# A change to a kernel

A Trainium2 kernel in raw Bass. Each change is traced through the code before it is run; then its result is given, and at the end why.

## The inputs

From the reference program:

~~~python
kernel_name = 'mk_gps_d1_gnn_r8_20bd48'
~~~

The reference program's inputs, by name, type and shape:

~~~text
x: float32 [1250, 768]
src: int32 [41250]
dst: int32 [41250]
edge_type_34: int32 [41250]
L0_gnn_W_rel: float32 [34, 768, 768]
L0_gnn_W_root: float32 [768, 768]
L0_gnn_b_rgcn: float32 [768]
L0_gnn_W_gcn: float32 [768, 768]
L0_gnn_b_gcn: float32 [768]
L0_mix_w_qkv: float32 [768, 768]
L0_mix_temp: float32 [12, 1]
L0_mix_w_out: float32 [768, 768]
L0_mix_b_out: float32 [768]
L0_ffn_g1: float32 [768]
L0_ffn_b1: float32 [768]
L0_ffn_g2: float32 [768]
L0_ffn_b2: float32 [768]
L0_ffn_Wr: float32 [768]
L0_ffn_br: float32 []
L0_ffn_Wq: float32 [768, 768]
L0_ffn_bq: float32 [768]
L0_ffn_Wk: float32 [768, 768]
L0_ffn_bk: float32 [768]
L0_ffn_Wv: float32 [768, 768]
L0_ffn_bv: float32 [768]
L0_ffn_Wo: float32 [768, 768]
L0_ffn_bo: float32 [768]
L0_ffn_Wm: float32 [768, 768]
L0_ffn_bm: float32 [768]
L0_ffn_W1: float32 [768, 384]
L0_ffn_bf1: float32 [384]
L0_ffn_W2: float32 [384, 768]
L0_ffn_bf2: float32 [768]
~~~

## The kernel

This version passes the check below. Parts that the changes do not touch are left out, as marked.

~~~python
from contextlib import ExitStack
import math
import concourse.bass as bass
from concourse import mybir
ALU = mybir.AluOpType
ACT = mybir.ActivationFunctionType
AX = mybir.AxisListType
F32 = mybir.dt.float32
F32R = mybir.dt.float32r
F16 = mybir.dt.float16
I32 = mybir.dt.int32
U32 = mybir.dt.uint32
U16 = mybir.dt.uint16
N, D = 1250, 768
NT, T = 125, 10
KC = D // 128
HALF = D // 2
E = 41250
EC = E // NT
R = 34
NREL = R + 2
EB = 128
G = 2
SBE = EB * G
NSB = 2 * math.ceil((E // SBE + T) / 2)
NSB = 4 * math.ceil(NSB / 4)
NB = NSB * G
PAIRS, PT = NREL // 2, 2 * T
COUNT_PAIRS = math.ceil(NSB / PT)
# ... lines 30 to 36 stand in the diff
FF = 384
FK = FF // 128
EPS = 1e-5
MAGIC = 12582912.0
COLS = [(0, 416), (416, 416), (832, 418)]
SCRATCH = {
    "y": (NREL * N, D),
    "table": (EB * NBP, 4),
    "x1": (N, D),
    "hidden": (N, D),
    "mix": (N, D),
    "hf": (N, D),
    "score": (N,),
    "rank": (N,),
}
class Chain:
    def __init__(self, eng, sem):
        self.eng, self.sem, self.n, self.i, self.per = eng, sem, 0, None, 0
    def __call__(self, ins):
        self.n += 1
        ins.then_inc(self.sem, 1)
        self.wait()
    def wait(self):
        self.eng.wait_ge(self.sem, self.n if self.i is None else self.i * self.per + self.n)
    def enter(self, i, per):
        self.i, self.per, self.start = i, per, self.n
    def leave(self, times):
        assert self.n - self.start == self.per, (self.n - self.start, self.per)
        self.n = self.start + self.per * times
        self.i = None
def build(nc, a, out, scr):
    stack = ExitStack()
    with stack, nc.allow_non_contiguous_dma(reason="bias columns and 1250 scores, a few KB"):
        _build(nc, a, out, scr, stack)
def _build(nc, a, out, scr, top):
    def allocate(ctx, **where):
        def sb(name, shape, dt=F32):
            return ctx.enter_context(nc.sbuf_tensor(name, shape, dt, **where))
        return sb
    live = []
    def sem(name):
        live.append(nc.alloc_semaphore(name=name))
        return live[-1]
    def recycle():
        nc.clear_and_free_semaphores(live)
        live.clear()
        nc.all_engine_barrier()
    def sems(name, n):
        return [sem(f"{name}{i}") for i in range(n)]
    psum = top.enter_context(nc.psum_tensor("psum", [128, 8, 512], F32))
    def wide(slot, rows=NT, w=HALF):
        return psum[0:rows, 2 * slot:2 * slot + 2, 0:w]
# ... lines 89 to 95 left out
    identh = sb0("identh", [128, 128], F16)
    ones = sb0("ones", [128, 128])
    iota16 = sb0("iota16", [128, N], F16)
    dinv = sb0("dinv", [NT, T])
    prefix = sb0("prefix", [NT, NT])
    def stats(dve, link, src, tmp, mv, t):
        for h in range(2):
            ins = nc.vector.bn_stats(tmp[:, t, h * 6:h * 6 + 6], src[:, t, h * HALF:(h + 1) * HALF])
            link(ins)
# ... lines 105 to 109 left out
    def rows_mm(slot, ah, al, wh, wl, cols, kc=KC):
        last = None
        for k in range(kc):
            for h in range(2):
                last = split_mm(psum[0:cols.stop - cols.start, 2 * slot + h, 0:HALF], ah[:, k, cols], al[:, k, cols],
                                wh[:, k, h * HALF:(h + 1) * HALF], wl[:, k, h * HALF:(h + 1) * HALF],
                                k == 0, k == kc - 1)
        return last
    def polish(link, r, v, tmp):
        link(nc.vector.tensor_tensor(tmp, r, r, ALU.mult))
        link(nc.vector.tensor_tensor(tmp, tmp, v, ALU.mult))
        link(nc.vector.tensor_scalar(tmp, tmp, -0.5, 1.5, ALU.mult, ALU.add))
        link(nc.vector.tensor_tensor(r, r, tmp, ALU.mult))
    def norm_block(tag, src_dram, xs, then, sink=None):
        with ExitStack() as ctx:
# ... lines 125 to 128 left out
            ld, st, sq, ch, co = (sem(tag + n) for n in ("loaded", "stats", "sqrt", "chain", "const"))
            block = ctx.enter_context(nc.Block())
            @block.sync
            def _(sp):
                if src_dram is not None:
                    sp.dma_start(xs[:, :, :], tiled(src_dram)).then_inc(ld, 16)
            @block.gpsimd
            def _(pool):
                if tag == "ln_x":
                    nc.gpsimd.memset(ident[:, :], 0.0).then_inc(co, 1)
                    nc.gpsimd.memset(identh[:, :], 0.0).then_inc(co, 1)
                    nc.gpsimd.memset(ones[:, :], 1.0).then_inc(co, 1)
                    pool.iota(iota16[:, :], pattern=[[1, N]], base=0, channel_multiplier=0,
                              allow_small_or_imprecise_dtypes=True).then_inc(co, 1)
                    pool.wait_ge(co, 4)
                    for m in (ident, identh):
# ... lines 145 to 153 left out
            def _(dve):
                link = Chain(dve, ch)
                if src_dram is not None:
                    dve.wait_ge(ld, 16)
# ... lines 158 to 165 left out
    def transpose_block(tag, xs, ah, al):
        with ExitStack() as ctx:
            tr, hi, lo = (sem(tag + n) for n in ("transposed", "high", "low"))
# ... lines 169 to 183 left out
            def _(act):
                for t in range(T):
                    act.wait_ge(tr, t + 1)
                    for h in range(2):
                        nc.scalar.activation(part(ah, t)[:, h], src(t)[:, h], ACT.Copy).then_inc(hi, 1)
            @block.vector
            def _(dve):
                for t in range(T):
                    dve.wait_ge(hi, 2 * t + 2)
                    for h in range(2):
                        nc.vector.tensor_tensor(part(al, t)[:, h], src(t)[:, h], part(ah, t)[:, h].bitcast(F32),
                                                ALU.subtract).then_inc(lo, 1)
    def rows_block(tag, ah, al, weights, sink, kc=KC, loads=(), stores=()):
        with ExitStack() as ctx:
# ... lines 198 to 200 left out
            ld, hi, lo, mm, ev, ch, xt = (sem(tag + n) for n in ("loaded", "high", "low", "product", "taken", "chain", "extra"))
            block = ctx.enter_context(nc.Block())
            J = len(weights)
            @block.sync
            def _(sp):
                for j, w in enumerate(weights):
                    if j:
                        sp.wait_ge(lo, j)
                    sp.dma_start(raw[:, :, :], chunked(w)).then_inc(ld, 16)
                for to, src in loads:
                    sp.dma_start(to, src).then_inc(xt, 16)
                for n, (to, src) in enumerate(stores):
                    sp.wait_ge(ev, T * (len(weights) - 1) + n + 1)
# ... lines 214 to 216 left out
            def _(act):
                for j in range(J):
                    act.wait_ge(ld, 16 * (j + 1))
                    if j:
                        act.wait_ge(mm, T * j)
                    nc.scalar.activation(wh[:, :, :], raw[:, :, :], ACT.Copy).then_inc(hi, 1)
            @block.vector
            def _(dve):
                link = Chain(dve, ch)
                if loads:
                    dve.wait_ge(xt, 16 * len(loads))
                for j in range(J):
                    dve.wait_ge(hi, j + 1)
                    nc.vector.tensor_tensor(wl[:, :, :], raw[:, :, :], wh[:, :, :].bitcast(F32),
                                            ALU.subtract).then_inc(lo, 1)
                    for t in range(T):
                        dve.wait_ge(mm, T * j + t + 1)
                        sink(dve, link, j, t, wide(t % 4)).then_inc(ev, 1)
            @block.tensor
            def _(pe):
                for j in range(J):
                    pe.wait_ge(lo, j + 1)
                    for t in range(T):
# ... lines 240 to 244 left out
                        rows_mm(t % 4, ah, al, wh, wl, slice(t * NT, (t + 1) * NT), kc).then_inc(mm, 1)
    tab, tab_rows = scr["table"], scr["table"].rearrange("(q b) f -> q b f", q=EB)
# ... lines 247 to 250 left out
    tile_of = sbg("tile_of", [1, NSBP], I32)
    records = sbg("records", [EB, max(EC * 5, NBP * 4)])
    rec = records[0:NT, 0:EC * 5].rearrange("p (c f) -> p c f", f=5)
    table = records[:, 0:NBP * 4].rearrange("p (b f) -> p b f", f=4)
    ct = sbg("ct", [NT, T, N], U16)
    cnt = sbg("cnt", [R, N + 2])
# ... lines 257 to 259 left out
    with ExitStack() as ctx:
        xs = allocate(ctx)("xs", [NT, T, D])
        norm_block("ln_x", a["x"], xs, lambda dve, link, t, m, r: link(
            nc.vector.tensor_scalar(xs[:, t, :], xs[:, t, :], m, r, ALU.subtract, ALU.mult)))
        transpose_block("tr_x", xs, ath, atl)
    def order_block():
        with ExitStack() as ctx:
# ... lines 267 to 270 left out
            hot, inc = sb("hot", [NT, T, EC]), sb("inc", [NT, T, EC])
# ... lines 272 to 274 left out
            sbi, sbt = sb("sbi", [1, NSBP]), sb("sbt", [1, NSBP])
            fill = sb("fill", [128, NBP, 4])
            ld, ch, co, tt, px, fl, pr = (sem("ord_" + n) for n in ("loaded", "chain", "const", "total", "prefix", "fill", "prepared"))
            block = ctx.enter_context(nc.Block())
            @block.sync
            def _(sp):
                for f, name in enumerate(("dst", "src", "edge_type_34")):
                    sp.dma_start(raw[:, f, :], a[name].rearrange("(p c) -> p c", p=NT)).then_inc(ld, 16)
                sp.wait_ge(pr, 1)
                sp.dma_start(tab_rows, fill[:, :, :]).then_inc(fl, 16)
                sp.wait_ge(fl, 16)
            @block.gpsimd
            def _(pool):
                pool.iota(sbi[:, :], pattern=[[1, NSBP]], base=0, channel_multiplier=0,
# ... lines 289 to 295 left out
            def _(dve):
                link = Chain(dve, ch)
# ... lines 298 to 301 left out
                dve.wait_ge(ld, 48)
# ... lines 303 to 308 left out
                for k in range(T):
                    link(nc.vector.tensor_scalar(hot[:, k, :], tid[:, :], float(k), None, ALU.is_equal))
                    link(nc.vector.tensor_tensor_scan(inc[:, k, :], one[:, :], hot[:, k, :], 0.0, ALU.mult, ALU.add))
                nc.vector.tensor_copy(total[:, :], inc[:, :, EC - 1]).then_inc(tt, 1)
                link(nc.vector.scalar_tensor_tensor(rec[:, :, 0].bitcast(U32), typ, float(N), src, ALU.mult, ALU.add))
                link(nc.vector.tensor_copy(rec[:, :, 1], src))
                link(nc.vector.scalar_tensor_tensor(rec[:, :, 2], tid[:, :], -float(NT), dst, ALU.mult, ALU.add))
# ... lines 316 to 319 left out
                link(nc.vector.tensor_scalar(nb[:, :], both[:, 1, :], 1.0 / SBE, (SBE - 1.0) / SBE - 0.5 + 0.5 / SBE,
                                             ALU.mult, ALU.add))
                link(nc.vector.tensor_scalar(nb[:, :], nb[:, :], MAGIC, None, ALU.add))
                link(nc.vector.tensor_scalar(nb[:, :], nb[:, :], MAGIC, None, ALU.subtract))
                link(nc.vector.tensor_tensor_scan(cum[:, :], one[:, 0:T], nb[:, :], 0.0, ALU.mult, ALU.add))
                link(nc.vector.tensor_tensor(first[:, :], cum[:, :], nb[:, :], ALU.subtract))
                link(nc.vector.tensor_scalar(off[:, :], first[:, :], float(SBE), -1.0, ALU.mult, ALU.add))
                link(nc.vector.tensor_tensor(off[:, :], off[:, :], both[:, 0, :], ALU.add))
                for k in range(T):
                    dest = pos if k == 0 else tmp
                    link(nc.vector.scalar_tensor_tensor(dest[:, :], inc[:, k, :], off[:, k:k + 1], hot[:, k, :], ALU.add, ALU.mult))
                    if k:
                        link(nc.vector.tensor_tensor(pos[:, :], pos[:, :], tmp[:, :], ALU.add))
                link(nc.vector.tensor_scalar(tmp[:, :], pos[:, :], 1.0 / EB, -0.5 + 0.5 / EB, ALU.mult, ALU.add))
                link(nc.vector.tensor_scalar(tmp[:, :], tmp[:, :], MAGIC, None, ALU.add))
                link(nc.vector.tensor_scalar(tmp[:, :], tmp[:, :], MAGIC, None, ALU.subtract))
                link(nc.vector.scalar_tensor_tensor(pos[:, :], tmp[:, :], -float(EB), pos[:, :], ALU.mult, ALU.add))
                link(nc.vector.scalar_tensor_tensor(rec[:, :, 4].bitcast(U32), pos[:, :], float(NBP), tmp[:, :], ALU.mult, ALU.add))
# ... lines 338 to 340 left out
                link(nc.vector.tensor_copy(tile_of[:, :], sbt[:, :]))
    order_block()
    def relation_block():
        with ExitStack() as ctx:
# ... lines 345 to 350 left out
            cur = [sb(f"c_cur{s}", [EB, G, 4]) for s in range(2)]
            src = [sb(f"c_src{s}", [EB, G, N], F16) for s in range(2)]
            dst = [sb(f"c_dst{s}", [EB, G, NT], F16) for s in range(2)]
            rel = [sb(f"c_rel{s}", [EB, G, R], F16) for s in range(2)]
            deg, tmp = sb("deg", [NT, T]), sb("c_tmp", [NT, T])
            ld, hi, lo, mm, ev = (sem("rel_" + n) for n in ("loaded", "high", "low", "product", "taken"))
            yst, sct, cp = sems("y_stored", 2), sems("scattered", 2), sem("record_copied")
            tl, ch, hot, cm, fl, dg, sq = (sem("cnt_" + n) for n in (
                "table_loaded", "chain", "onehot", "product", "added", "degree", "sqrt"))
            block = ctx.enter_context(nc.Block())
            weights = a["L0_gnn_W_rel"].rearrange("r (k p) n -> r p k n", p=128)
# ... lines 362 to 365 left out
            def _(sp):
                sp.dma_start(raw[:, :, :], weights[0]).then_inc(ld, 16)
                sp.wait_ge(lo, 1)
                sp.dma_start(raw[:, :, :], weights[1]).then_inc(ld, 16)
                def pair(p, row, following):
                    for s in range(2):
# ... lines 372 to 375 left out
                        if following is not None:
                            sp.wait_ge(lo, p * 2 + s + 2)
                            sp.dma_start(raw[:, :, :], following(s)).then_inc(ld, 16)
                def pairs(p0, p1):
                    with sp.Fori(p0, p1) as p:
                        pair(p, lambda n: yv[bass.ds(p * PT + n, 1)].rearrange("a p d -> (a p) d"),
                             lambda s: weights[bass.ds(p * 2 + s + 2, 1)].rearrange("a p k n -> (a p) k n"))
# ... lines 383 to 385 left out
                sp.dma_start(table[:, :, :], tab_rows).then_inc(tl, 16)
# ... lines 387 to 393 left out
            def _(act):
                act.wait_ge(ld, 16)
                nc.scalar.activation(wh[0][:, :, :], raw[:, :, :], ACT.Copy).then_inc(hi, 1)
                def pair(p, last):
                    for n in range(PT):
                        s, t = n // T, n % T
                        act.wait_ge(mm, p * PT + n + 1 + DONE)
                        if n >= 2 or not isinstance(p, int) or p:
                            act.wait_ge(yst[n % 2], p * (PT // 2 * 16) + (n // 2) * 16)
                        nc.scalar.activation(halves(ys[n % 2][:, :]), wide(n % 2), ACT.Copy).then_inc(ev, 1)
                        if t == 0 and not (last and s == 1):
                            act.wait_ge(ld, p * 32 + s * 16 + 32)
                            nc.scalar.activation(wh[1 - s][:, :, :], raw[:, :, :], ACT.Copy).then_inc(hi, 1)
                        if last and n == T:
                            act.wait_ge(ch, NSBP + DEGREES)
                            nc.scalar.activation(dinv[:, :], deg[:, :], ACT.Sqrt).then_inc(sq, 1)
                pair(0, False)
                with act.Fori(1, PAIRS - 1) as p:
# ... lines 412 to 414 left out
            def _(dve):
                def low(s):
                    return nc.vector.tensor_tensor(wl[s][:, :, :], raw[:, :, :], wh[s][:, :, :].bitcast(F32), ALU.subtract)
                link = Chain(dve, ch)
# ... lines 419 to 421 left out
                link(nc.vector.memset(cnt[:, :], 0.0))
                with dve.Fori(0, COUNT_FROM) as p:
# ... lines 424 to 426 left out
                def onehots(s, c):
                    link(nc.vector.tensor_copy(cur[s][:, :, :], table[:, bass.ds(c * G, G), :]))
                    for g in range(G):
                        nc.vector.tensor_scalar(src[s][:, g, :], iota16[:, :], cur[s][:, g, 1:2], None, ALU.is_equal)
                        nc.vector.tensor_scalar(dst[s][:, g, :], iota16[:, 0:NT], cur[s][:, g, 2:3], None, ALU.is_equal)
                        ins = nc.vector.tensor_scalar(rel[s][:, g, :], iota16[:, 0:R], cur[s][:, g, 3:4], None, ALU.is_equal)
                    ins.then_inc(hot, 1)
                def add(c):
                    v = dve.value_load(tile_of[0:1, bass.ds(c, 1)], min_val=0, max_val=T - 1)
                    d = bass.ds(v * NT, NT)
                    dve.wait_ge(cm, c + 1)
                    a8 = ct[:, 0:8, d].rearrange("p (a b) n -> p a b n", a=2)
                    nc.vector.tensor_tensor(a8, a8, psum[0:NT, 4:6, 0:4 * NT].rearrange("p a (b n) -> p a b n", b=4), ALU.add)
                    nc.vector.tensor_tensor(ct[:, 8:10, d], ct[:, 8:10, d],
                                            psum[0:NT, 6, 0:2 * NT].rearrange("p (b n) -> p b n", b=2), ALU.add)
                    nc.vector.tensor_tensor(cnt[:, d], cnt[:, d], psum[0:R, 6, 2 * NT:3 * NT], ALU.add).then_inc(fl, 1)
                    dve.wait_ge(fl, c + 2)
                dve.wait_ge(tl, 16)
                onehots(0, 0)
                with dve.Fori(0, COUNT_PAIRS) as q:
                    link.enter(q, PT)
# ... lines 448 to 453 left out
                    link.leave(COUNT_PAIRS)
# ... lines 455 to 461 left out
                link(nc.vector.tensor_scalar(cnt[:, :], cnt[:, :], 1.0, None, ALU.max))
                link(nc.vector.reciprocal(cnt[:, :], cnt[:, :]))
            @block.tensor
            def _(pe):
                pe.sem_inc(mm, DONE)
                pe.sem_inc(ev, FREE)
                pe.sem_inc(fl, 1)
                def count(s, c):
                    pe.wait_ge(hot, c + 1)
                    pe.wait_ge(fl, c + 1)
                    for g in range(G):
                        for i in range(T):
                            nc.tensor.matmul(psum[0:NT, 4 + i // 4, (i % 4) * NT:(i % 4 + 1) * NT],
                                             src[s][:, g, i * NT:(i + 1) * NT], dst[s][:, g, :],
                                             start=(g == 0 and i % 4 == 0), stop=(g == G - 1), skip_group_check=True)
                        last = nc.tensor.matmul(psum[0:R, 6, 2 * NT:3 * NT], rel[s][:, g, :], dst[s][:, g, :],
                                                start=False, stop=(g == G - 1), skip_group_check=True)
                    last.then_inc(cm, 1)
                def pair(p, c=None, degrees=False):
                    for n in range(PT):
                        s, t = n // T, n % T
                        if t == 0:
                            pe.wait_ge(lo, p * 2 + s + 1)
                        pe.wait_ge(ev, p * PT + n - 1 + FREE)
                        rows_mm(n % 2, ath, atl, wh[s], wl[s], slice(t * NT, (t + 1) * NT)).then_inc(mm, 1)
                        if c is not None:
                            count(n % 2, c * PT + n)
                        if degrees and n == 1:
                            pe.wait_ge(fl, COUNT_PAIRS * PT + 1)
                            for i in range(T):
                                last = nc.tensor.matmul(psum[0:NT, 7, i:i + 1], cnt[:, i * NT:(i + 1) * NT], ones[0:R, 0:1],
                                                        start=True, stop=True)
                            last.then_inc(dg, 1)
                with pe.Fori(0, COUNT_FROM) as p:
                    pair(p)
                with pe.Fori(0, COUNT_PAIRS) as q:
                    pair(q + COUNT_FROM, q)
                pair(PAIRS - 1, degrees=True)
            @block.gpsimd
            def _(pool):
                def scatter(c, s, first):
                    if not first:
                        pool.wait_ge(sct[s], c * 16)
                    nc.gpsimd.tensor_copy(rcur[s][:, :].bitcast(U32),
                                          rec[:, bass.ds(c * 2 + s, 1), :].rearrange("p a f -> p (a f)").bitcast(U32)).then_inc(cp, 1)
                    pool.wait_ge(cp, c * 2 + s + 1)
                    pool.nop(nofuse=True)
                    pool.indirect_dma_start(out=tab, out_offset=bass.IndirectOffsetOnAxis(rcur[s][:, 4:5].bitcast(U32), 0),
                                            in_=rcur[s][:, 0:4], in_offset=None).then_inc(sct[s], 16)
                scatter(0, 0, True)
                scatter(0, 1, True)
                with pool.Fori(1, EC // 2) as c:
                    scatter(c, 0, False)
                    scatter(c, 1, False)
                for s in range(2):
                    pool.wait_ge(sct[s], 16 * (EC // 2))
    relation_block()
    xform.close()
    room = [allocate(top, side="right")(f"room{i}", [128, T * D]) for i in range(1)]
    acc = room[0][0:NT, :].rearrange("p (t d) -> p t d", t=T)
    def gather_block():
# ... lines 523 to 542 stand in the diff
                sp.dma_start(bias[:, :], spread(a["L0_gnn_b_rgcn"], NT)).then_inc(ld, 16)
            @block.gpsimd
            def _(pool):
                def fetch(i, s, first):
                    if not first:
                        pool.wait_ge(mm, (i - 1) * (SL // G) + s // G + 1)
                    nc.gpsimd.tensor_copy(row[s][:, :], table[:, bass.ds(i * SL + s, 1), 0:1].rearrange("p a f -> p (a f)").bitcast(U32)).then_inc(cp, 1)
                    pool.wait_ge(cp, i * SL + s + 1)
                    pool.nop(nofuse=True)
                    pool.indirect_dma_start(out=yg[s][:, :], out_offset=None, in_=y,
                                            in_offset=bass.IndirectOffsetOnAxis(row[s][:, :], 0)).then_inc(gl[s], 16)
                for s in range(SL):
                    fetch(0, s, True)
                with pool.Fori(1, NB // SL) as i:
                    for s in range(SL):
# ... lines 558 to 575 stand in the diff
                    for g in range(G):
                        for part in range(2):
# ... lines 578 to 644 stand in the diff
    with ExitStack() as ctx:
        sb = allocate(ctx)
        hh, hl = sb("h1_high", [128, KC, N], F32R), sb("h1_low", [128, KC, N], F32R)
        transpose_block("tr_h1", acc, hh, hl)
        rows_block("gcn_", hh, hl, [a["L0_gnn_W_gcn"]], lambda dve, link, j, t, rows: nc.vector.tensor_scalar(
            halves(acc[:, t, :]), rows, dinv[:, t:t + 1], None, ALU.mult))
    room.append(allocate(top, side="right")("room1", [128, T * D]))
    gn = room[1][0:NT, :].rearrange("p (t d) -> p t d", t=T)
    def propagate_block():
        with ExitStack() as ctx:
            sb = allocate(ctx)
            ctf = sb("ctf", [NT, T, N])
            bias = sb("p_bias", [NT, D])
            ld, ch, rd, mm, ev = (sem("prop_" + n) for n in ("loaded", "chain", "ready", "product", "taken"))
            block = ctx.enter_context(nc.Block())
            @block.sync
            def _(sp):
                sp.dma_start(bias[:, :], spread(a["L0_gnn_b_gcn"], NT)).then_inc(ld, 16)
            @block.tensor
            def _(pe):
                for t in range(T):
                    pe.wait_ge(rd, t + 1)
                    if t >= 4:
                        pe.wait_ge(ev, t - 3)
                    for i in range(T):
                        for h in range(2):
                            last = nc.tensor.matmul(psum[0:NT, 2 * (t % 4) + h, 0:HALF], ctf[:, i, t * NT:(t + 1) * NT],
                                                    acc[:, i, h * HALF:(h + 1) * HALF], start=(i == 0), stop=(i == T - 1))
                    last.then_inc(mm, 1)
            @block.vector
            def _(dve):
                link = Chain(dve, ch)
                for t in range(T):
                    cols = slice(t * NT, (t + 1) * NT)
                    link(nc.vector.tensor_copy(ctf[:, :, cols], ct[:, :, cols]))
                    nc.vector.tensor_tensor(ctf[:, t, cols], ctf[:, t, cols], ident[0:NT, 0:NT], ALU.add).then_inc(rd, 1)
                dve.wait_ge(ld, 16)
                for t in range(T):
                    dve.wait_ge(mm, t + 1)
                    nc.vector.scalar_tensor_tensor(halves(gn[:, t, :]), wide(t % 4), dinv[:, t:t + 1], halves(bias[:, :]),
                                                   ALU.mult, ALU.add).then_inc(ev, 1)
    propagate_block()
    recycle()
    graph.close()
    w = acc
    def mix_block():
        with ExitStack() as ctx:
            sb = allocate(ctx)
            w2 = sb("w2", [NT, T, D])
# ... lines 694 to 698 left out
            ld, ch, sq, cs, nr, tr, ex, bk, dt = (sem("mix_" + n) for n in (
                "loaded", "chain", "squared", "column_sums", "norms", "transposed", "exp", "back", "dots"))
            lc, pc, dd = sem("mix_logits_done"), sem("mix_pi_done"), sem("mix_dots_in")
            block = ctx.enter_context(nc.Block())
            def per_head(ap):
                return ap.unsqueeze(2).broadcast_to([NT, H, DH])
# ... lines 705 to 707 left out
            def _(sp):
                sp.dma_start(w[:, :, :], tiled(y[(R + 1) * N:(R + 2) * N, :])).then_inc(ld, 16)
                sp.dma_start(temp[:, :], spread(a["L0_mix_temp"].rearrange("h a -> (h a)"), NT)).then_inc(ld, 16)
            @block.tensor
            def _(pe):
                for t in range(T):
                    pe.wait_ge(sq, t + 1)
                    for h in range(2):
                        last = nc.tensor.matmul(psum[0:NT, h, 0:HALF], ones[0:NT, 0:NT], w2[:, t, h * HALF:(h + 1) * HALF],
# ... lines 717 to 727 left out
                for t in range(T):
                    pe.wait_ge(dd, t + 1)
                    for h in range(2):
                        last = nc.tensor.matmul(psum[0:NT, h, 0:HALF], ones[0:NT, 0:NT], w2[:, t, h * HALF:(h + 1) * HALF],
# ... lines 732 to 734 left out
            def _(act):
# ... lines 736 to 738 left out
                nc.scalar.activation(lt[:, :], lt[:, :], ACT.Exp, bias=mx[:, :], accum_out=sm[:, :]).then_inc(nr, 1)
            @block.vector
            def _(dve):
                link = Chain(dve, ch)
                dve.wait_ge(ld, 32)
                for t in range(T):
                    nc.vector.tensor_tensor(w2[:, t, :], w[:, t, :], w[:, t, :], ALU.mult).then_inc(sq, 1)
# ... lines 746 to 749 left out
                for t in range(T):
                    x = tmp[t % 2]
                    link(nc.vector.tensor_tensor(x[:, :], w[:, t, :], scale[:, :], ALU.mult))
                    link(nc.vector.tensor_tensor(x[:, :], x[:, :], x[:, :], ALU.mult))
                    link(nc.vector.tensor_reduce(lg[:, t, :], by_head(x[:, :]), AX.X, ALU.add))
                    nc.vector.tensor_tensor(lg[:, t, :], lg[:, t, :], temp[:, :], ALU.mult).then_inc(lc, 1)
# ... lines 756 to 759 left out
                nc.vector.tensor_scalar(mx[:, :], mx[:, :], -1.0, None, ALU.mult).then_inc(ex, 1)
                dve.wait_ge(nr, 2)
                link(nc.vector.reciprocal(sm[:, :], sm[:, :]))
                link(nc.vector.tensor_scalar(lt[:, :], lt[:, :], sm[:, :], None, ALU.mult))
# ... lines 764 to 766 left out
                nc.vector.tensor_scalar(pt[:, :], lt[:, :], sp2[:, :], None, ALU.mult).then_inc(pc, 1)
# ... lines 768 to 770 left out
                for t in range(T):
                    nc.vector.tensor_tensor(by_head(w2[:, t, :]), by_head(w2[:, t, :]), per_head(pn[:, t, :]), ALU.mult).then_inc(dd, 1)
                    link(nc.vector.tensor_tensor(by_head(w[:, t, :]), by_head(w[:, t, :]), per_head(pi[:, t, :]), ALU.mult))
# ... lines 774 to 776 left out
                link(nc.vector.tensor_scalar(scale[:, :], scale[:, :], -1.0, None, ALU.mult))
                for t in range(T):
                    link(nc.vector.tensor_tensor(w[:, t, :], w[:, t, :], scale[:, :], ALU.mult))
    mix_block()
    with ExitStack() as ctx:
        sb = allocate(ctx)
        hh, hl = sb("mix_high", [128, KC, N], F32R), sb("mix_low", [128, KC, N], F32R)
        transpose_block("tr_mix", w, hh, hl)
        bias = sb("o_bias", [NT, D])
        def sink(dve, link, j, t, rows):
            g = halves(gn[:, t, :])
            link(nc.vector.tensor_tensor(g, g, rows, ALU.add))
            link(nc.vector.tensor_tensor(gn[:, t, :], gn[:, t, :], bias[:, :], ALU.add))
            return nc.vector.tensor_tensor(gn[:, t, :], gn[:, t, :], w[:, t, :], ALU.add)
        rows_block("wout_", hh, hl, [a["L0_mix_w_out"]], sink,
                   loads=[(bias[:, :], spread(a["L0_mix_b_out"], NT)), (w[:, :, :], tiled(a["x"]))],
                   stores=[(scr["x1"][t * NT:(t + 1) * NT, :], gn[:, t, :]) for t in range(T)])
    nrm = gn
    norm_block("ln_h", None, nrm, lambda dve, link, t, m, r: link(
        nc.vector.tensor_scalar(nrm[:, t, :], nrm[:, t, :], m, r, ALU.subtract, ALU.mult)))
    def affine_norm(tag, xs, g, b, store):
        with ExitStack() as ctx:
            sb = allocate(ctx)
            gain, shift = sb(tag + "gain", [NT, D]), sb(tag + "shift", [NT, D])
            gl, st = sem(tag + "gain_loaded"), sem(tag + "stored")
# ... lines 802 to 810 left out
            def then(dve, link, t, m, r):
                link(nc.vector.tensor_scalar(xs[:, t, :], xs[:, t, :], m, r, ALU.subtract, ALU.mult))
                link(nc.vector.tensor_tensor(xs[:, t, :], xs[:, t, :], gain[:, :], ALU.mult))
# ... lines 814 to 823 left out
    def route_block():
        with ExitStack() as ctx:
# ... lines 826 to 833 left out
            sel = sb("sel", [NT, T, TOP])
            nselt = sb("nselt", [128, KC, TOP])
            total, pt, ptb = sb("r_total", [128, 1]), sb("r_pt", [128, KC]), sb("r_ptb", [128, KC, NT])
            ld, ldw, co, ch, zs, ex, sc, sd, rk, rd = (sem("rt_" + n) for n in (
                "loaded", "weights_loaded", "const", "chain", "z", "exp", "scores", "score_rows", "ranks", "rank_rows"))
            po, pd, sl, ns, nd, qd, pw = (sem("rt_" + n) for n in (
                "pooled", "pooled_ready", "selector", "selected", "selected_ready", "queries", "pooled_w"))
            qe = sem("rt_queries_taken")
# ... lines 842 to 844 left out
            def _(sp):
                sp.dma_start(wr[:, :], spread(a["L0_ffn_Wr"], NT)).then_inc(ld, 16)
                sp.dma_start(br[:, :], spread(a["L0_ffn_br"], NT)).then_inc(ld, 16)
                sp.dma_start(bq[:, :], a["L0_ffn_bq"].rearrange("(k p) -> p k", p=128)).then_inc(ld, 16)
# ... lines 849 to 869 left out
            def _(pe):
# ... lines 871 to 880 left out
                for k in range(KC):
                    for h in range(2):
                        last = nc.tensor.matmul(psum[0:NT, 2 + h, 0:HALF], ptb[:, k, :], wm[:, k, h * HALF:(h + 1) * HALF],
                                                start=(k == 0), stop=(k == KC - 1))
                last.then_inc(pw, 1)
                pe.wait_ge(sl, T)
                for k in range(KC):
                    if k >= 2:
                        pe.wait_ge(nd, k - 1)
                    for t in range(T):
                        last = nc.tensor.matmul(psum[:, 4 + k % 2, 0:TOP], nrm[:, t, k * 128:(k + 1) * 128], sel[:, t, :],
# ... lines 892 to 902 left out
            def _(dve):
                link = Chain(dve, ch)
                dve.wait_ge(ld, 48)
                dve.wait_ge(co, 3)
                for t in range(T):
                    link(nc.vector.scalar_tensor_tensor(junk[:, 0:D], nrm[:, t, :], 1.0, wr[:, :], ALU.mult, ALU.mult, accum_out=z[:, t:t + 1]))
# ... lines 909 to 915 left out
                link(nc.vector.tensor_scalar(pt[:, :], psum[:, 0, 0:KC], total[:, :], None, ALU.mult))
                nc.vector.tensor_copy(ptb[:, :, :], pt[:, :].unsqueeze(2).broadcast_to([128, KC, NT])).then_inc(pd, 1)
                dve.wait_ge(sd, 32)
                for t in range(T):
                    link(nc.vector.tensor_scalar(junk[:, :], srow[:, :], score[:, t:t + 1], None, ALU.is_lt, ALU.add, accum_out=rank[:, t:t + 1]))
                    link(nc.vector.tensor_scalar(junk2[:, :], iota[:, :], idx[:, t:t + 1], None, ALU.is_lt))
                    link(nc.vector.scalar_tensor_tensor(junk[:, :], srow[:, :], score[:, t:t + 1], junk2[:, :], ALU.is_equal, ALU.mult, accum_out=ties[:, t:t + 1]))
# ... lines 923 to 925 left out
                for t in range(T):
                    nc.vector.tensor_scalar(sel[:, t, :], iota[:, 0:TOP], rank[:, t:t + 1], None, ALU.is_equal).then_inc(sl, 1)
# ... lines 928 to 933 left out
                for i in range(2):
                    link(nc.vector.tensor_scalar(selt[:, i, :], rrow[:, :], iotaj[:, i:i + 1], None, ALU.is_equal))
# ... lines 936 to 939 left out
    def cols_block(tag, ah, al, weight, oc, bias_dram, sink, kc=KC):
        with ExitStack() as ctx:
# ... lines 942 to 944 left out
            bias = sb(tag + "bias", [128, oc])
            ld, hi, lo, mm, ev = (sem(tag + n) for n in ("loaded", "high", "low", "product", "taken"))
            block = ctx.enter_context(nc.Block())
            @block.sync
            def _(sp):
                sp.dma_start(raw[:, :, :], chunked(weight)).then_inc(ld, 16)
                sp.dma_start(bias[:, :], bias_dram.rearrange("(k p) -> p k", p=128)).then_inc(ld, 16)
            @block.scalar
            def _(act):
                act.wait_ge(ld, 32)
                nc.scalar.activation(wh[:, :, :], raw[:, :, :], ACT.Copy).then_inc(hi, 1)
                for n in range(oc * 3):
                    o, c = n // 3, n % 3
                    act.wait_ge(mm, n + 1)
                    sink(o, slice(COLS[c][0], COLS[c][0] + COLS[c][1]), psum[:, n % 8, 0:COLS[c][1]], bias[:, o:o + 1]).then_inc(ev, 1)
            @block.vector
            def _(dve):
                dve.wait_ge(hi, 1)
                nc.vector.tensor_tensor(wl[:, :, :], raw[:, :, :], wh[:, :, :].bitcast(F32), ALU.subtract).then_inc(lo, 1)
            @block.tensor
            def _(pe):
                pe.wait_ge(lo, 1)
                for n in range(oc * 3):
                    o, (c0, cn) = n // 3, COLS[n % 3]
                    if n >= 8:
                        pe.wait_ge(ev, n - 7)
                    for k in range(kc):
                        f = slice(o * 128, (o + 1) * 128)
                        last = split_mm(psum[:, n % 8, 0:cn], wh[:, k, f], wl[:, k, f],
                                        ah[:, k, c0:c0 + cn], al[:, k, c0:c0 + cn], k == 0, k == kc - 1)
                    last.then_inc(mm, 1)
    v = acc
    kt = room[1][:, 0:KC * N].rearrange("p (k n) -> p k n", k=KC)
    with ExitStack() as ctx:
        sb = allocate(ctx)
        hh, hl = sb("n_high", [128, KC, N], F32R), sb("n_low", [128, KC, N], F32R)
        transpose_block("tr_n", nrm, hh, hl)
        bias = sb("mv_bias", [NT, D])
        def mix_sink(dve, link, j, t, rows):
            link(nc.vector.tensor_tensor(halves(acc[:, t, :]), rows, halves(bias[:, :]), ALU.add))
            link(nc.vector.scalar_tensor_tensor(acc[:, t, :], pooled_w[:, :], score[:, t:t + 1], acc[:, t, :], ALU.mult, ALU.add))
            return nc.vector.tensor_scalar(acc[:, t, :], acc[:, t, :], unrouted[:, t:t + 1], None, ALU.mult)
        rows_block("wm_", hh, hl, [a["L0_ffn_Wm"]], mix_sink, loads=[(bias[:, :], spread(a["L0_ffn_bm"], NT))],
                   stores=[(scr["mix"][t * NT:(t + 1) * NT, :], acc[:, t, :]) for t in range(T)])
        rows_block("wv_", hh, hl, [a["L0_ffn_Wv"]],
                   lambda dve, link, j, t, rows: nc.vector.tensor_tensor(halves(v[:, t, :]), rows, halves(bias[:, :]), ALU.add),
                   loads=[(bias[:, :], spread(a["L0_ffn_bv"], NT))])
        cols_block("wk_", hh, hl, a["L0_ffn_Wk"], KC, a["L0_ffn_bk"],
                   lambda o, cols, got, b: nc.scalar.activation(kt[:, o, cols], got, ACT.Identity, bias=b))
    ctxs = sbk("ctxs", [TH, 2, D])
    def attention_block():
        with ExitStack() as ctx:
# ... lines 997 to 1000 left out
            qk, mxs, ex, tr, tc, pv, cx, ch = (sem("att_" + n) for n in (
                "scores", "max", "exp", "transposed", "copied", "context", "context_taken", "chain"))
# ... lines 1003 to 1006 left out
            def _(pe):
                def scores(u):
# ... lines 1009 to 1013 left out
                    for c, (c0, cn) in enumerate(COLS):
                        last = nc.tensor.matmul(psum[0:TH, 3 * s + c, 0:cn], qt[rows, h // 2, i * TH:(i + 1) * TH],
                                                kt[rows, h // 2, c0:c0 + cn], start=True, stop=True)
# ... lines 1017 to 1038 left out
            def _(act):
                for u in range(U):
# ... lines 1041 to 1044 left out
                    nc.scalar.activation(p[s][:, 0:832].rearrange("p (a n) -> p a n", a=2), psum[0:TH, 3 * s:3 * s + 2, 0:416], ACT.Exp,
                                         bias=nm[:, s, 0:1], scale=0.125, accum_out=sm[:, s, 0:1]).then_inc(ex, 1)
                    nc.scalar.activation(p[s][:, 832:N], psum[0:TH, 3 * s + 2, 0:418], ACT.Exp,
                                         bias=nm[:, s, 0:1], scale=0.125, accum_out=sm[:, s, 1:2]).then_inc(ex, 1)
            @block.vector
            def _(dve):
                link = Chain(dve, ch)
                def maximum(u):
# ... lines 1053 to 1057 left out
                    nc.vector.tensor_scalar(nm[:, s, 0:1], mx[:, s, 0:1], -0.125, None, ALU.mult).then_inc(mxs, 1)
                maximum(0)
                for u in range(U):
# ... lines 1061 to 1072 left out
                    nc.vector.tensor_scalar(ctxs[:, i, h * DH:(h + 1) * DH], psum[0:TH, 3 * s + 2, 440:440 + DH], rs[:, s, 0:1],
                                            None, ALU.mult).then_inc(cx, 1)
    attention_block()
    hf, mixed = gn, acc
    def merge_block():
        with ExitStack() as ctx:
# ... lines 1079 to 1081 left out
            ld, ldh, tr, tc, om, oe, mm, ev, ch, st = (sem("mg_" + n) for n in (
                "loaded", "rows_loaded", "transposed", "copied", "out_product", "out_taken", "merged", "taken", "chain", "stored"))
            block = ctx.enter_context(nc.Block())
            @block.sync
            def _(sp):
                sp.dma_start(wo[:, :, :], chunked(a["L0_ffn_Wo"])).then_inc(ld, 16)
                sp.dma_start(bo[:, :], spread(a["L0_ffn_bo"], TH)).then_inc(ld, 16)
# ... lines 1089 to 1091 left out
            def _(pe):
# ... lines 1093 to 1098 left out
                pe.wait_ge(ld, 32)
# ... lines 1100 to 1106 left out
                for t in range(T):
# ... lines 1108 to 1113 left out
                    last.then_inc(mm, 1)
            @block.vector
            def _(dve):
# ... lines 1117 to 1120 left out
                dve.wait_ge(ld, 32)
# ... lines 1122 to 1124 left out
                for t in range(T):
                    link(nc.vector.tensor_tensor(hf[:, t, :], hf[:, t, :], mixed[:, t, :], ALU.add))
                    dve.wait_ge(mm, t + 1)
# ... lines 1128 to 1131 left out
    with ExitStack() as ctx:
        sb = allocate(ctx)
# ... lines 1134 to 1141 left out
        with ExitStack() as c2:
            hi = sem("f_hi")
            block = c2.enter_context(nc.Block())
            @block.scalar
            def _(act):
                for k in range(FK):
                    nc.scalar.activation(fh[:, k, :], f[:, k, :], ACT.Copy).then_inc(hi, 1)
# ... lines 1149 to 1153 left out
        bias = sb("f2_bias", [NT, D])
# ... lines 1155 to 1183 left out
~~~

## The check

Each version is built for the chip and then run in the instruction-level simulator with its race detector on. The run must end, and the outputs must be finite and agree with the reference within bounds. A version can fail by a data race, a semaphore race, a deadlock, NaN or inf, wrong values, a read of memory that it has not written, or a refusal by the build. The simulator fills memory that was never written with NaN and refuses most reads of bytes that still belong to an earlier tile.

## Change 1, to the kernel above

~~~diff
--- before.py
+++ after.py
@@ -30,7 +30,7 @@
 NSBP = COUNT_PAIRS * PT + 1
 NBP = NSBP * G
 COUNT_FROM = PAIRS - 1 - COUNT_PAIRS
-assert NSBP >= NSB + 2
+assert NSBP >= NSB + 3
 H, DH = 12, 64
 TOP = int(round(0.15 * N))
 TH = TOP // 2
@@ -523,20 +523,24 @@
         with ExitStack() as ctx:
             sb = allocate(ctx)
             SL = 4 * G
+            PIECES = 8
             yg = [sb(f"yg{s}", [EB, D]) for s in range(SL)]
             row = [sb(f"row{s}", [EB, 1], U32) for s in range(SL)]
-            cur = [sb(f"g_cur{s}", [EB, G, 4]) for s in range(2)]
-            rel = [sb(f"g_rel{s}", [EB, G, R], F16) for s in range(2)]
+            cur = [sb(f"g_cur{s}", [EB, G, 4]) for s in range(4)]
+            rel = sb("g_rel", [EB, NBP, R], F16)
             relt = [sb(f"g_relt{s}", [R, G, EB], F32R) for s in range(2)]
             parts = sb("inv_parts", [R, 2, N + 2], F32R)
             inv = [sb(f"g_inv{s}", [R, 2, NT + 1], F32R) for s in range(2)]
-            sel = [sb(f"g_sel{s}", [EB, G, NT]) for s in range(2)]
+            sel = [sb(f"g_sel{s}", [EB, G, NT]) for s in range(4)]
             bias = sb("g_bias", [NT, D])
             iota32 = sb("iota32", [EB, NT])
             gl = sems("rows_gathered", SL)
-            cp, ld, ch, hot, trn, rt, vv, sl, mm, fl = (sem("gat_" + n) for n in (
-                "row_copied", "loaded", "chain", "onehot", "transposed", "relation_rows", "weights", "selector", "product", "added"))
+            cp, ld, ch, hot, ip, trn, rt, vv, sl, mm, fl = (sem("gat_" + n) for n in (
+                "row_copied", "loaded", "chain", "onehot", "inverse_parts", "transposed", "relation_rows", "weights",
+                "selector", "product", "added"))
             block = ctx.enter_context(nc.Block())
+            LAST = NSB + 2
+            cuts = [min(NBP, round(NBP * i / PIECES)) for i in range(PIECES + 1)]
             @block.sync
             def _(sp):
                 sp.dma_start(acc[:, :, :], tiled(y[R * N:(R + 1) * N, :])).then_inc(ld, 16)
@@ -558,18 +562,22 @@
                         fetch(i, s, False)
             @block.scalar
             def _(act):
-                with act.Fori(0, NSB // 2 + 1) as p:
+                act.wait_ge(ip, 1)
+                with act.Fori(0, LAST // 2) as p:
                     for s in range(2):
-                        act.wait_ge(trn, p * 2 + s + 1)
+                        n = p * 2 + s
+                        v = act.value_load(tile_of[0:1, bass.ds(n, 1)], min_val=0, max_val=T - 1)
+                        act.wait_ge(trn, n + 1)
+                        nc.scalar.activation(inv[s][:, :, :], parts[:, :, bass.ds(v * NT, NT + 1)].bitcast(F32), ACT.Copy)
                         nc.scalar.activation(relt[s][:, :, :], psum[0:R, 4 + s, 0:G * EB].rearrange("p (g e) -> p g e", g=G),
                                              ACT.Copy).then_inc(rt, 1)
             @block.tensor
             def _(pe):
                 pe.sem_inc(fl, 2)
                 def transposes(s, n):
-                    pe.wait_ge(hot, n + 1)
                     for g in range(G):
-                        last = nc.tensor.matmul(psum[0:R, 4 + s, g * EB:(g + 1) * EB], rel[s][:, g, :], identh[:, :], start=True, stop=True)
+                        last = nc.tensor.matmul(psum[0:R, 4 + s, g * EB:(g + 1) * EB], rel[:, bass.ds(n * G + g, 1), :].rearrange("p a r -> p (a r)"),
+                                                identh[:, :], start=True, stop=True)
                     last.then_inc(trn, 1)
                 def weights(s, n):
                     pe.wait_ge(rt, n + 1)
@@ -578,67 +586,66 @@
                             last = nc.tensor.matmul(psum[:, 6 + s, g * EB:g * EB + NT + 1], relt[s][:, g, :], inv[s][:, part, :],
                                                     start=(part == 0), stop=(part == 1))
                     last.then_inc(vv, 1)
-                def sums(p, q, s, n):
+                def sums(p, q, n):
+                    s = q % 2
                     pe.wait_ge(sl, n + 1)
                     pe.wait_ge(fl, n + 1)
                     for g in range(G):
                         slot = G * q + g
                         pe.wait_ge(gl[slot], p * 16 + 16)
                         for h in range(2):
-                            last = nc.tensor.matmul(psum[0:NT, 2 * s + h, 0:HALF], sel[s][:, g, :], yg[slot][:, h * HALF:(h + 1) * HALF],
+                            last = nc.tensor.matmul(psum[0:NT, 2 * s + h, 0:HALF], sel[q][:, g, :], yg[slot][:, h * HALF:(h + 1) * HALF],
                                                     start=(g == 0), stop=(g == G - 1))
                     last.then_inc(mm, 1)
+                pe.wait_ge(hot, 1)
                 transposes(0, 0)
                 transposes(1, 1)
                 weights(0, 0)
+                transposes(0, 2)
+                weights(1, 1)
+                pe.wait_ge(hot, PIECES)
                 with pe.Fori(0, NSB // 4) as p:
                     for q in range(4):
-                        transposes(q % 2, p * 4 + q + 2)
-                        weights(1 - q % 2, p * 4 + q + 1)
-                        sums(p, q, q % 2, p * 4 + q)
+                        n = p * 4 + q
+                        transposes((q + 1) % 2, n + 3)
+                        pe.wait_ge(sl, n + 1)
+                        weights(q % 2, n + 2)
+                        sums(p, q, n)
             @block.vector
             def _(dve):
                 link = Chain(dve, ch)
-                dve.wait_ge(ld, 32)
+                link(nc.vector.tensor_copy(parts[:, 0, :], cnt[:, :]))
+                nc.vector.tensor_tensor(parts[:, 1, :], cnt[:, :], parts[:, 0, :].bitcast(F32), ALU.subtract).then_inc(ip, 1)
+                for c0, c1 in zip(cuts, cuts[1:]):
+                    nc.vector.tensor_tensor(rel[:, c0:c1, :], table[:, c0:c1, 3:4].broadcast_to([EB, c1 - c0, R]),
+                                            iota16[:, 0:R].unsqueeze(1).broadcast_to([EB, c1 - c0, R]), ALU.is_equal).then_inc(hot, 1)
                 link(nc.vector.tensor_copy(iota32[:, :], iota16[:, 0:NT]))
-                link(nc.vector.tensor_copy(parts[:, 0, :], cnt[:, :]))
-                link(nc.vector.tensor_tensor(parts[:, 1, :], cnt[:, :], parts[:, 0, :].bitcast(F32), ALU.subtract))
-                for t in range(T):
-                    link(nc.vector.tensor_tensor(acc[:, t, :], acc[:, t, :], bias[:, :], ALU.add))
-                def tile_index(n):
-                    return dve.value_load(tile_of[0:1, bass.ds(n, 1)], min_val=0, max_val=T - 1)
-                def prepare(s, n, last_use):
-                    if last_use is not None:
-                        dve.wait_ge(vv, last_use)
-                    link(nc.vector.tensor_copy(cur[s][:, :, :], table[:, bass.ds(n * G, G), :]))
-                    nc.vector.tensor_copy(inv[s][:, :, :], parts[:, :, bass.ds(tile_index(n) * NT, NT + 1)].bitcast(F32))
-                    for g in range(G):
-                        ins = nc.vector.tensor_scalar(rel[s][:, g, :], iota16[:, 0:R], cur[s][:, g, 3:4], None, ALU.is_equal)
-                    ins.then_inc(hot, 1)
-                def select(s, n):
+                def select(q, n):
+                    link(nc.vector.tensor_copy(cur[q][:, :, :], table[:, bass.ds(n * G, G), :]))
                     dve.wait_ge(vv, n + 1)
                     for g in range(G):
-                        ins = nc.vector.scalar_tensor_tensor(sel[s][:, g, :], iota32[:, :], cur[s][:, g, 2:3],
-                                                             psum[:, 6 + s, g * EB:g * EB + NT], ALU.is_equal, ALU.mult)
+                        ins = nc.vector.scalar_tensor_tensor(sel[q][:, g, :], iota32[:, :], cur[q][:, g, 2:3],
+                                                             psum[:, 6 + q % 2, g * EB:g * EB + NT], ALU.is_equal, ALU.mult)
                     ins.then_inc(sl, 1)
                 def add(s, n):
-                    v = tile_index(n)
+                    v = dve.value_load(tile_of[0:1, bass.ds(n, 1)], min_val=0, max_val=T - 1)
                     o = acc[:, bass.ds(v, 1), :].rearrange("p a (h n) -> p (a h) n", h=2)
                     dve.wait_ge(mm, n + 1)
                     nc.vector.tensor_tensor(o, o, wide(s), ALU.add).then_inc(fl, 1)
-                    dve.wait_ge(fl, n + 3)
-                prepare(0, 0, None)
-                prepare(1, 1, None)
                 select(0, 0)
-                with dve.Fori(0, NSB // 2) as p:
-                    link.enter(p, 2)
-                    for s in range(2):
-                        n = p * 2 + s
-                        dve.wait_ge(sl, n + 1)
-                        prepare(s, n + 2, n + 1)
-                        select(1 - s, n + 1)
-                        add(s, n)
-                    link.leave(NSB // 2)
+                select(1, 1)
+                dve.wait_ge(ld, 32)
+                with dve.Fori(0, NSB // 4) as p:
+                    link.enter(p, 4)
+                    for q in range(4):
+                        n = p * 4 + q
+                        select((q + 2) % 4, n + 2)
+                        dve.wait_ge(fl, n + 2)
+                        add(q % 2, n)
+                    link.leave(NSB // 4)
+                dve.wait_ge(fl, NSB + 2)
+                for t in range(T):
+                    nc.vector.tensor_tensor(acc[:, t, :], acc[:, t, :], bias[:, :], ALU.add)
     gather_block()
     def bias_row(ctx, name, src):
         return allocate(ctx)(name, [NT, D]), spread(src, NT)
~~~

### Trace

1. The hunks, in order.
   - Hunk 1: the assert becomes `NSBP >= NSB + 3`.
   - Hunk 2: `cur` and `sel` go from 2 to 4 copies. `rel` becomes one [128, NBP, 34] F16 tile. Semaphore `ip`, `PIECES`, `LAST` and `cuts` are added.
   - Hunk 3: ACT gains a wait on `ip`, a `value_load` and the copy into `inv[s]`. PE `transposes` reads `rel` at a dynamic block and loses its per-trip `hot` wait.
   - Hunk 4: `sums` uses `sel[q]`. The PE prologue and loop run one transpose and one weight step further ahead. DVE loses `prepare`, selects two ahead, waits on `fl` before `add`, and adds `bias` to `acc` at the end.

2. Constants. E // SBE = 161, so NSB = 172, NB = 344, COUNT_PAIRS = 9, NSBP = 181 and NBP = 362. The assert asks 181 >= 175 and holds. LAST = 174, so ACT runs 87 trips of 2. NSB // 4 = 43 trips on PE and DVE.

3. Space. `rel` takes 362·34·2 = 24616 bytes. With `yg` 24576, `parts` 10016, `sel` 4000, `bias` 3072, `relt` 2048, `inv` 2016 and small tiles, the block needs about 71 KB. The later gcn section holds `hh` and `hl` (60000 bytes) plus three 18432-byte weight tiles if `raw`, `wh` and `wl` are the chunked sizes used there, over the same live `records`, `ct`, `cnt` and `acc`. `hh`, `hl` and even one weight tile already exceed 71 KB, so the growth fits.

4. Are the `rel` bytes written before PE reads them? The cuts are 0, 45, 90, 136, 181, 226, 272, 317, 362. `pe.wait_ge(hot, 1)` covers blocks 0 to 44. Prologue transposes 0, 1, 2 read blocks 0 to 5. `pe.wait_ge(hot, PIECES)` stands before the loop, whose `transposes((q + 1) % 2, n + 3)` reach n = 174, blocks 348 and 349. All are below 362 and written. `table` was loaded over all NBP blocks by `sp.dma_start(table[:, :, :], tab_rows)` in the earlier block.

5. Operands of the new comparison. `table[:, c0:c1, 3:4]` and `iota16[:, 0:R].unsqueeze(1)` are broadcast to [128, c, 34]. Both are SBUF inputs starting at partition 0, and the output is SBUF F16. Relation numbers below 34 are exact in F16. The result equals the old `tensor_scalar` result element for element.

6. `parts`: the high half is linked, then the low half increments `ip`. ACT waits `ip` 1 before any read. The slice `bass.ds(v * NT, NT + 1)` ends at most at 1251, inside 1252. `tile_of` is read up to n = 173, inside 181, and was written in `order_block`. ACT has SBUF read and write access, and `wh` already shows an ACT Copy into F32R.

7. Can ACT overwrite `inv[s]` while PE still reads it? The old `dve.wait_ge(vv, last_use)` is gone. ACT trip n writes after `trn >= n + 1`, meaning transpose n is complete. PE order is T0, T1, W0, T2, W1, then T3, W2, T4, W3. Thus Tn always follows W(n-2), the previous reader of that copy. The Trainium skill's TensorE page states that MATMULs start and complete in program order, so trn = n + 1 implies W(n-2) has ended. The same argument protects `relt[s]`.

8. Does PE see `inv[s]` before using it? The `inv` copy carries no increment; the following `relt` activation increments `rt`. Both are ACT instructions in one strict FIFO queue, with the increment on the later one. `weights` waits `rt >= n + 1`. The two outputs are different tiles, and the second is issued behind the first, so completion of the second is the signal used.

9. PSUM banks 4 and 5. T2 rewrites bank 4 after W0, which waited `rt` 1, so ACT had read bank 4. T3 rewrites bank 5 after W1 with `rt` 2. In the loop T(n+3) follows W(n+1), which waited `rt >= n + 2`, exactly the read of step n + 1 from the same bank. ACT and PE therefore never share one.

10. Banks 6 and 7. `weights(q % 2, n + 2)` rewrites the bank of step n behind `pe.wait_ge(sl, n + 1)`, which select n raises on its last instruction. Select n reads `6 + q % 2` after `vv >= n + 1`. Parity: n + 2 and q agree modulo 2, and so do the `inv` and `relt` indices.

11. `sel[q]` and `cur[q]`. In trip n DVE writes slot (q + 2) % 4 for n + 2. Its last reader is sums(n - 2). `add` for n - 2 came earlier on DVE and waited `mm >= n - 1`, which that sums raised. At n = 2, slot 0 is rewritten after add 0 waited mm 1. `cur` is read only by DVE and each copy is linked before use.

12. `acc` and `fl`. PE sets `fl` to 2. Add n brings it to n + 3. `dve.wait_ge(fl, n + 2)` before add n therefore requires adds 0 to n - 1; at n = 0 it requires only the PE increment. `sums` waits `fl >= n + 1`, so add n - 2 has released its bank pair. The final wait of 174 equals 2 + 172. Only then does the `bias` addition touch `acc`, on disjoint t, and `dve.wait_ge(ld, 32)` came before the loop.

13. Do the last bias additions need an increment before the next block reads `acc`? `propagate_block` ends with writes to `gn` whose last `ev` counts nobody waits for, and later code reads `gn`; the ordering there comes from leaving the `Block`. The same exit stands between these additions and `transpose_block("tr_h1", ...)`.

14. Deadlock and final counts. T gives 175, ACT `rt` 174, `vv` 174, `sl` 174 and `mm` 172. At PE trip n the wait `sl >= n + 1` needs DVE select n, which sits in DVE trip n - 2 behind add n - 3 and sums(n - 3), already issued on PE. W(n+2) needs `rt` n + 3, which needs T(n+2), issued the trip before. sums(n) needs add n - 2, whose own mm comes from sums(n - 2). No cycle appears. The pool's `mm` waits are unchanged and max out at 42·4 = 168, below 172.

15. Chain count. One link per select, four selects per trip, and `link.enter(p, 4)` agrees with the assertion in `leave`.

16. New dynamic operands: the PE stationary `rel[:, bass.ds(n * G + g, 1), :]` keeps one row step in dim 0 and a contiguous 34-element run. The Trainium skill does not say that a register-held offset is barred there. `act.value_load` is likewise new on that engine.

17. Weighing. No fault was met. The riskiest access is the ACT write of `inv[s]` without the `vv` wait; it is closed by `act.wait_ge(trn, n + 1)` together with PE program order. What remains is builder acceptance of the dynamic stationary operand. The forecast is a pass.

Verdict before the run: it passes the check (chance of passing: 85 in 100).

### Result

The version passed the check.

## Why change 1 passed

A near version failed with a data race:

~~~text
PsumBankConflict: PSUM bank conflict (core 0): DVE READ(psum) and the earlier PE WRITE(psum) both use PSUM bank 6, partitions 0-31, and nothing orders them: the earlier instruction is PE instruction #17012 and engine DVE is only synchronized with PE instructions through #17000.
Prior Instruction I-5648 :  PE Matmult out=[dt.float32@psum_set+3200:[[4096, 128], [1, 126]]] in=[dt.float32r@g_inv0_set+126:[[252, 34], [1, 126]], dt.float32r@g_relt0_set+128:[[256, 34], [1, 128]]] start_tensor_calc=False stop_tensor_calc=True tile_size=(64, 128) tile_position=(0, 0)  update:S[gat_weights]++1
[cut]
~~~

From that version to this one:

~~~diff
--- before.py
+++ after.py
@@ -31,5 +31,5 @@
 NBP = NSBP * G
 COUNT_FROM = PAIRS - 1 - COUNT_PAIRS
-assert NSBP >= NSB + 2
+assert NSBP >= NSB + 3
 H, DH = 12, 64
 TOP = int(round(0.15 * N))
@@ -609,4 +609,5 @@
                         n = p * 4 + q
                         transposes((q + 1) % 2, n + 3)
+                        pe.wait_ge(sl, n + 1)
                         weights(q % 2, n + 2)
                         sums(p, q, n)
~~~

The easiest place to break is PSUM banks 6 and 7. PE's `weights(q % 2, n + 2)` rewrites the bank that held step n's weights, which DVE's `select` for n reads through `psum[:, 6 + q % 2, ...]`. The line added just before it, `pe.wait_ge(sl, n + 1)`, keeps them apart, because select n raises `sl` on its last instruction.

The near version lacks that line. The nearest earlier `sl` wait on PE is then the one in `sums` of trip n − 1, which only proves select n − 1; at n = 0 there is none. The wait in `sums(p, q, n)` comes after the rewrite.

Its message fits. The prior instruction updates `gat_weights`, reads `g_inv0_set+126` and `g_relt0_set+128`, and writes `psum_set+3200`, which is 6·512 + 128. That is the last matmul of a `weights` call: bank 6, g = 1, part 1. DVE is synchronized with PE only through #17000, while the write is #17012. The reader is not named, but in this block DVE reads banks 6 and 7 only in `select`.

The rule is in the message, and the PSUM page agrees: nothing may leave two engines unordered on one bank and quadrant.

The trace in hindsight. The forecast was right. Step 10 decided it: it paired the rewrite by `weights(q % 2, n + 2)` with `pe.wait_ge(sl, n + 1)`, the line whose absence made the near version fail.

The run proved no conclusion false, but the comparison in step 13 does not hold: `propagate_block()` is followed by `recycle()`, which calls `nc.all_engine_barrier()`, so that case does not show that leaving the `Block` gives the order.

Step 8 infers that the `inv` copy has finished from the increment on the next ACT instruction, and step 13 leans on leaving the `Block`. Step 16 left open whether the builder takes the register-held offset on the stationary operand and `value_load` on ACT. The pass settles these for the build and the simulator; a chip run is not run.

To carry over. When a software pipeline is made to run one step further ahead, check for each double-buffered PSUM bank that the producer's rewrite stands after a wait on the previous reader's increment, not merely before a later step that holds such a wait.
